# A change to a kernel

A Trainium2 kernel in raw Bass. Each change is traced through the code before it is run; then its result is given, and at the end why.

## The inputs

The reference program's inputs, by name, type and shape:

~~~text
x: float32 [8, 128, 128]
cond_1024: float32 [8, 128]
ctx_1024: float32 [8, 120, 128]
L0_xcond_w_ada: float32 [128, 1152]
L0_xcond_b_ada: float32 [1152]
L0_xcond_w_qkv: float32 [128, 384]
L0_xcond_b_qkv: float32 [384]
L0_xcond_w_so: float32 [128, 128]
L0_xcond_b_so: float32 [128]
L0_xcond_w_q: float32 [128, 128]
L0_xcond_b_q: float32 [128]
L0_xcond_w_kv: float32 [128, 256]
L0_xcond_b_kv: float32 [256]
L0_xcond_w_co: float32 [128, 128]
L0_xcond_b_co: float32 [128]
L0_xcond_w_m1: float32 [128, 1024]
L0_xcond_b_m1: float32 [1024]
L0_xcond_w_m2: float32 [512, 128]
L0_xcond_b_m2: float32 [128]
L1_xcond_W_mod: float32 [128, 768]
L1_xcond_b_mod: float32 [768]
L1_xcond_W_qkv: float32 [128, 384]
L1_xcond_b_qkv: float32 [384]
L1_xcond_W_proj: float32 [128, 128]
L1_xcond_b_proj: float32 [128]
L1_xcond_W_qc: float32 [128, 128]
L1_xcond_b_qc: float32 [128]
L1_xcond_W_kvc: float32 [128, 256]
L1_xcond_b_kvc: float32 [256]
L1_xcond_W_cproj: float32 [128, 128]
L1_xcond_b_cproj: float32 [128]
L1_xcond_W_mlp1: float32 [128, 512]
L1_xcond_b_mlp1: float32 [512]
L1_xcond_W_mlp2: float32 [512, 128]
L1_xcond_b_mlp2: float32 [128]
L2_xcond_Wq: float32 [128, 128]
L2_xcond_bq: float32 [128]
L2_xcond_Wkv: float32 [128, 256]
L2_xcond_bkv: float32 [256]
L2_xcond_Wp: float32 [128, 128]
L2_xcond_bp: float32 [128]
L2_xcond_Wss_q: float32 [128, 256]
L2_xcond_bss_q: float32 [256]
L2_xcond_Wss_kv: float32 [128, 256]
L2_xcond_bss_kv: float32 [256]
L3_xcond_ln1_w: float32 [256, 128]
L3_xcond_ln1_b: float32 [256]
L3_xcond_ln2_w: float32 [256, 128]
L3_xcond_ln2_b: float32 [256]
L3_xcond_ln3_w: float32 [256, 128]
L3_xcond_ln3_b: float32 [256]
L3_xcond_qkv_w: float32 [384, 128]
L3_xcond_sa_out_w: float32 [128, 128]
L3_xcond_q_w: float32 [128, 128]
L3_xcond_k_w: float32 [128, 128]
L3_xcond_v_w: float32 [128, 128]
L3_xcond_ca_out_w: float32 [128, 128]
L3_xcond_ffn_w1: float32 [512, 128]
L3_xcond_ffn_b1: float32 [512]
L3_xcond_ffn_w2: float32 [128, 512]
L3_xcond_ffn_b2: float32 [128]
~~~

## The kernel

This version passes the check below. Parts that the changes do not touch are left out, as marked.

~~~python
from contextlib import ExitStack
import numpy as np
import concourse.bass as bass
from concourse import mybir
F32 = mybir.dt.float32
BF16 = mybir.dt.bfloat16
ALU = mybir.AluOpType
ACT = mybir.ActivationFunctionType
AX = mybir.AxisListType.X
B, L, C, LC = 8, 128, 128, 120
H = 16
D = C // H
G = 4
J = H // G
SHIFT = 32
HID = 512
CH = HID // C
SCALE = float(D) ** -0.5
S = H // 2
R = 2 * D
PARTS = 3
Q_SLOTS = [(0, 3, 2), (0, 2, 1)]
K_SLOTS = [(0, 1, 3), (1, 1, 3), (2, 1, 2)]
TAKEN = -3.0e38
MODS = ["L0a", "L0c", "L0m", "L1a", "L1m", "L2q", "L2kv", "L31", "L32", "L33"]
# ... lines 26 to 31 stand in the diff
        self.ctx, self.rope, self.bias, self.gate, self.act = ctx, rope, bias, gate, act
        self.attn = kind != "mlp"
        self.keys = LC if ctx is not None else L
BLOCKS = [
    Blk("soft", "sa0", mod=0, windows=2, gate=0),
    Blk("topk", "xa0", mod=1, ctx=0, gate=1),
    Blk("mlp", "ml0", mod=2, gate=2, act=ACT.Silu),
    Blk("soft", "sa1", mod=3, gate=3),
    Blk("soft", "xa1", ctx=1),
    Blk("mlp", "ml1", mod=4, gate=4, act=ACT.Gelu_apprx_tanh),
    Blk("soft", "xa2", mod=5, eps=1e-5, ctx=2),
    Blk("soft", "sa3", mod=7, eps=1e-5, rope=True, bias=False),
    Blk("soft", "xa3", mod=8, eps=1e-5, ctx=0, rope=True, bias=False),
# ... lines 45 to 50 stand in the diff
for _k in BLOCKS:
    for _w, _n in ((("q", C), ("k", C), ("qr", C * _k.rope), ("kr", C * _k.rope), ("v", C), ("o", C)) if _k.attn
                   else (("w1", HID * (2 if _k.act == ACT.Silu else 1)), ("w2", HID))):
        if _n:
            WCOL[_k.name, _w] = _at
            _at += _n
WTOT = _at
WSPLIT = [WCOL["xa0", "q"], WCOL["ml0", "w1"], WCOL["sa1", "q"], WCOL["xa2", "q"], WTOT]
# ... lines 59 to 68 left out
CTOT = 642
def build(nc, x, cond_t, ctx_n, ctx_t, wmod, bmod, wts, bias, consts, out, scratch):
    with ExitStack() as ctx:
        def sb(name, shape, dt=F32):
            return ctx.enter_context(nc.sbuf_tensor(name, shape, dt))
        def sem(name):
            return ctx.enter_context(nc.semaphore(name))
        def sems(name, n=G):
            return [sem(f"{name}{i}") for i in range(n)]
        bank_a = [ctx.enter_context(nc.psum_tensor(f"bank_a{i}", [128, 512], F32)) for i in range(2)]
        bank_b = [ctx.enter_context(nc.psum_tensor(f"bank_b{i}", [128, 512], F32)) for i in range(2)]
        bank_o = ctx.enter_context(nc.psum_tensor("bank_o", [128, 512], F32))
        bank_p = ctx.enter_context(nc.psum_tensor("bank_p", [128, 512], F32))
        bank_f = ctx.enter_context(nc.psum_tensor("bank_f", [128, 512], F32))
        bank_m = ctx.enter_context(nc.psum_tensor("bank_m", [128, 512], F32))
# ... lines 84 to 86 left out
        c_sb = sb("c_sb", [128, CTOT])
        wmod_sb = sb("wmod_sb", [128, NVEC * C])
        bmod_sb = sb("bmod_sb", [128, NVEC])
        cond_sb = sb("cond_sb", [128, B])
        scond_sb = sb("scond_sb", [128, B])
        mods = sb("mods", [128, NVEC * B])
        bprime = sb("bprime", [128, NBLK])
        gbias = sb("gbias", [128, GATED * B])
        ctxn_sb = sb("ctxn_sb", [LC, B * C])
        ctx_sb = [sb(f"ctx_sb{i}", [128, B * LC]) for i in range(3)]
        cstat = sb("cstat", [LC, B * 6])
        cmv = sb("cmv", [LC, B * 2])
        ceps = sb("ceps", [LC, 2 * B])
        crstd = sb("crstd", [LC, 2 * B])
        cnorm = sb("cnorm", [LC, 2 * B * C])
# ... lines 102 to 114 left out
        qk = [sb(f"qk{i}", [128, 2 * L]) for i in range(2)]
        ropec = sb("ropec", [128, 2 * L])
        ropes = sb("ropes", [128, 2 * L])
# ... lines 118 to 131 left out
        on = sb("on", [128, C])
        ont = sb("ont", [128, L])
        yt = sb("yt", [128, L])
        top = sb("top", [128, H * 16])
        nbias = sb("nbias", [128, H])
        s3 = sb("s3", [128, H * LC])
        ex = sb("ex", [128, H * LC])
        pn = sb("pn", [128, H * LC])
        act = [sb(f"act{i}", [128, HID]) for i in range(2)]
        hid = [sb(f"hid{i}", [128, HID]) for i in range(2)]
        x_in, w_in, small_in, wmod_in, ctx_in = sem("x_in"), sems("w_in", 5), sem("small_in"), sem("wmod_in"), sem("ctx_in")
        silu_c, consts_made, pads_zero, pads_made = sem("silu_c"), sem("consts_made"), sem("pads_zero"), sem("pads_made")
        mods_mm, mods_add, mods_made, bp_mm, bp_made = (
            sem("mods_mm"), sem("mods_add"), sem("mods_made"), sem("bp_mm"), sem("bp_made"))
        gb_made = sem("gb_made")
        c_stat, c_aggr, c_eps, c_rstd, c_norm, c_tr, c_out = (
            sem("c_stat"), sem("c_aggr"), sem("c_eps"), sem("c_rstd"), sem("c_norm"), sem("c_tr"), sem("c_out"))
        st_done, aggr_done, eps_done, rstd_done, xn_done = (
            sem("st_done"), sem("aggr_done"), sem("eps_done"), sem("rstd_done"), sem("xn_done"))
        xnt_done, ht_done, qkp_done, proj_done = sem("xnt_done"), sem("ht_done"), sem("qkp_done"), sem("proj_done")
        ph_done, pr_done, pm_done, parts_done = sem("ph_done"), sem("pr_done"), sem("pm_done"), sem("parts_done")
        parts_out, q_in, k_in = sems("parts_out", 2), sems("q_in", 2), sems("k_in", 2)
        ctx_copied, ropec_done, ropes_done = sem("ctx_copied"), sem("ropec_done"), sem("ropes_done")
        qk_done, v_done, qbd_done = sem("qk_done"), sem("v_done"), sem("qbd_done")
        a_done, a_free = sems("a_done"), sems("a_free")
        m1_done, r1_done, m2_done, mparts_done = sem("m1_done"), sem("r1_done"), sem("m2_done"), sem("mparts_done")
        mpt_done, mt_done = sem("mpt_done"), sem("mt_done")
        t8_done, tmr_done, t16_done, s3_done, mask_done, p_done = (
            sems("t8_done"), sems("tmr_done"), sems("t16_done"), sems("s3_done"), sems("mask_done"), sems("p_done"))
        b_done, pt_done, pv_done = sems("b_done"), sems("pt_done"), sems("pv_done", G - 1)
        o_done, o_free = sem("o_done"), sem("o_free")
        otn_done, rec_done, on_done, ont_done, ontc_done = (
            sem("otn_done"), sem("rec_done"), sem("on_done"), sem("ont_done"), sem("ontc_done"))
        y_done, yt_done, yb_done, xadd_done = sem("y_done"), sem("yt_done"), sem("yb_done"), sem("xadd_done")
        act_done, hid_done = sem("act_done"), sem("hid_done")
        stored = sem("stored")
# ... lines 168 to 173 left out
        def attn_(n):
            return before(n, "soft", "topk")
        def soft_(n):
            return before(n, "soft")
        def topk_(n):
            return before(n, "topk")
# ... lines 180 to 183 left out
        def rope_(n):
            return B * sum(k.rope for k in BLOCKS[:n])
        class At:
# ... lines 187 to 201 left out
            def wait(self, semaphore, base, back=0, carry=None):
                count = self.count(base, back)
                if carry and self.i is not None:
                    self.eng.wait_ge(*carry)
                self.wait_count(semaphore, count)
            def count(self, base, back=0):
                return self.value(1, base + 1 - back)
            def wait_count(self, semaphore, count):
                if self.i is not None or count > 0:
                    self.eng.wait_ge(semaphore, count)
            def wait_dma(self, semaphores, base, dmas, back=0):
                self.wait_count(semaphores[self.u], self.count_dma(base, dmas, back))
            def count_dma(self, base, dmas, back=0):
                unit = 16 * dmas
                return self.value(unit // 2, unit * (base // 2 + 1 - back // 2) - unit // 2 * self.u)
# ... lines 217 to 233 stand in the diff
                        step(*(At(eng, n, c + d, i, held) for d in near))
                for c in (5, 6, 7):
                    step(*(fixed(n, c + d) for d in near))
            step(fixed(NBLK, -1), None, None, None, None)
        def w(k, what, n=C, at=0):
            c = WCOL[k.name, what] + at
            return w_sb[:, c:c + n]
        def bcol(k, what, at=0):
            c = BCOL[k.name, what] + at
# ... lines 243 to 248 left out
            return t[:].rearrange("f (q t) -> f q t", q=2)
        block = ctx.enter_context(nc.Block())
        @block.sync
        def _(sp):
            sp.dma_start(cond_sb[:], cond_t).then_inc(small_in, 16)
# ... lines 254 to 260 stand in the diff
            for s, hi in zip(w_in[1:], WSPLIT[1:]):
                lo = WSPLIT[w_in.index(s) - 1]
                sp.dma_start(w_sb[:, lo:hi], wts[:, lo:hi]).then_inc(s, 16)
            part_of = [scratch[u].rearrange("q p f t -> f (q p) t") for u in range(2)]
            def parts_to_slots(a):
                if not a.k.attn:
                    return
                u, base = a.u, attn_(a.n)
                made, used = a.count(base), a.count(base, 2)
                out = a.count_dma(base, 1)
                q_read, k_read = a.count_dma(base, len(Q_SLOTS), 2), a.count_dma(base, len(K_SLOTS), 2)
                a.wait_count(parts_done, made)
                a.wait_count(q_in[u], q_read)
                a.wait_count(k_in[u], k_read)
                sp.dma_start(part_of[u], parts[u][:].rearrange("f (qp t) -> f qp t", t=L)).then_inc(parts_out[u], 16)
                a.wait_count(parts_out[u], out)
                for i, (tensor, slots, sem_in) in enumerate(((qst[u], Q_SLOTS, q_in[u]), (kst[u], K_SLOTS, k_in[u]))):
                    a.wait_count((qbd_done, b_done[G - 1])[i], used)
                    at = 0
                    for first, n, times in slots:
                        src = scratch[u][i, first:first + n].rearrange("p (r s) t -> (p r) (s t)", s=S)
                        if times > 1:
                            src = src[None].broadcast_to([times, n * R, S * L])
                        sp.dma_start(tensor[at:at + n * times * R, :], src).then_inc(sem_in, 16)
                        at += n * times * R
            pipeline(sp, lambda done, now, nxt, aft, far: parts_to_slots(aft) if aft is not None else None)
            for b in range(B):
                sp.wait_ge(xadd_done, xadd_(NBLK - 1) + b + 1)
                sp.dma_start(out[b, SHIFT:L, :], x_sb[0:L - SHIFT, b * C:(b + 1) * C]).then_inc(stored, 16)
                sp.dma_start(out[b, 0:SHIFT, :], x_sb[L - SHIFT:L, b * C:(b + 1) * C]).then_inc(stored, 16)
            sp.wait_ge(stored, 2 * 16 * B)
        @block.gpsimd
        def _(pool):
# ... lines 294 to 305 left out
            for wd in range(2):
                for j in range(J):
                    for t in vwin[wd]:
                        last = nc.gpsimd.memset(
                            t[64 * wd:64 * wd + 64, :].rearrange("p (g r) -> p g r", g=G)[:, :, 64 * j + 32 + j:64 * j + 33 + j], 1.0)
            last.then_inc(pads_made, 1)
            pool.wait_ge(pads_made, 1)
            def context():
                pool.wait_ge(c_aggr, 1)
                var = cmv[:].rearrange("p (b t) -> p b t", t=2)[:, :, 1]
                for e, eps in enumerate((1e-6, 1e-5)):
                    last = nc.gpsimd.tensor_scalar(ceps[:, e * B:(e + 1) * B], var, eps, None, ALU.add)
# ... lines 318 to 323 stand in the diff
                a.wait(xn_done, all_(a.n), 2, carry=(pads_made, 1))
                nc.gpsimd.tensor_scalar(vareps[:, u:u + 1], mv[:, 2 * u + 1:2 * u + 2], a.k.eps, None, ALU.add).then_inc(eps_done, 1)
                a.wait(eps_done, all_(a.n))
                nc.gpsimd.tensor_tensor(rstd[:, u:u + 1], vareps[:, u:u + 1], half_neg[:, 0:1], ALU.pow).then_inc(rstd_done, 1)
            def context_of(a):
                if a.k.ctx is None:
                    return
                if a.k.ctx and a.first:
                    pool.wait_ge(c_out, 10)
                if a.k.ctx == 0 and a.first:
# ... lines 334 to 347 stand in the diff
                u = a.u
                a.wait(pm_done, attn_(a.n))
                nc.gpsimd.tensor_tensor(part(parts[u], 2), both(pres[u]), part(parts[u], 1), ALU.subtract).then_inc(parts_done, 1)
            def keep_top(a):
                if a.k.kind != "topk":
                    return
                for g in range(G):
                    cols = slice(g * J * LC, (g + 1) * J * LC)
                    a.wait(s3_done[g], topk_(a.n), carry=(pads_made, 1))
                    nc.gpsimd.tensor_scalar(s3[:, cols], s3[:, cols], TAKEN, None, ALU.is_le).then_inc(mask_done[g], 1)
                    a.wait(mask_done[g], topk_(a.n))
                    a.wait(a_free[g], attn_(a.n))
                    a.wait(b_done[g], attn_(a.n), 1)
                    nc.gpsimd.tensor_tensor(pn[:, cols], ex[:, cols], s3[:, cols], ALU.mult).then_inc(p_done[g], 1)
            def step(done, now, nxt, aft, far):
# ... lines 363 to 369 stand in the diff
                if nxt is not None:
                    keep_top(nxt)
            pipeline(pool, step, context)
        @block.scalar
        def _(sc):
            sc.dma_start(x_sb[0:L - SHIFT, :].rearrange("p (b c) -> p b c", b=B), x[:, SHIFT:L, :].rearrange("b t c -> t b c")).then_inc(x_in, 16)
            sc.dma_start(x_sb[L - SHIFT:L, :].rearrange("p (b c) -> p b c", b=B), x[:, 0:SHIFT, :].rearrange("b t c -> t b c")).then_inc(x_in, 16)
            sc.dma_start(w_sb[:, 0:WSPLIT[0]], wts[:, 0:WSPLIT[0]]).then_inc(w_in[0], 16)
            sc.wait_ge(small_in, 64)
            nc.scalar.activation(scond_sb[:], cond_sb[:], ACT.Silu).then_inc(silu_c, 1)
            sc.wait_ge(mods_made, 1)
            sc.preload_act_table(ACT.Exp)
# ... lines 382 to 394 stand in the diff
                a.wait(xnt_done, all_(a.n))
                a.wait(proj_done, all_(a.n), 2)
                if a.k.mod is None:
                    nc.scalar.activation(ht[a.u][:], bank_p[:, 0:L], ACT.Copy).then_inc(ht_done, 1)
                else:
                    nc.scalar.activation(ht[a.u][:], bank_p[:, 0:L], ACT.Identity, bias=mods[:, a.one((NMOD + a.k.mod) * B)],
                                         scale=mods[:, a.one(a.k.mod * B)]).then_inc(ht_done, 1)
            def qk_out(a):
                if not a.k.attn or a.k.rope:
                    return
                u, n, k = a.u, a.k.keys, a.k
                a.wait(qkp_done, attn_(a.n))
                a.wait(parts_done, attn_(a.n), 2)
                if a.first and a.n == 0:
                    sc.wait_ge(pads_made, 1)
                nc.scalar.activation(qk[u][:, 0:L], bank_p[:, 0:L], ACT.Identity, bias=bcol(k, "q"))
                nc.scalar.activation(qk[u][:, L:L + n], bank_p[:, L:L + n], ACT.Identity, bias=bcol(k, "k")).then_inc(qk_done, 1)
            def high_part(a):
                if not a.k.attn:
                    return
                u, base = a.u, attn_(a.n)
                a.wait(qk_done, base)
                a.wait_dma(parts_out, base, 1, 2)
                nc.scalar.activation(part(parts[u], 0), both(qk[u]), ACT.Copy).then_inc(ph_done, 1)
            def v_out(a):
# ... lines 420 to 424 left out
                for wd in range(k.windows):
                    rows = slice(64 * wd, 64 * wd + 64) if k.windows == 2 else slice(0, n)
# ... lines 427 to 431 left out
                last.then_inc(v_done, 1)
            def maxima_out(a):
                if a.k.kind != "soft":
                    return
                a.wait(mpt_done, soft_(a.n))
                a.wait(b_done[G - 1], attn_(a.n), 1)
                nc.scalar.activation(mt[0:3 * H, :], bank_m[0:3 * H, 0:L // 2].bitcast(BF16), ACT.Copy).then_inc(mt_done, 1)
            def weights_out(a, g):
                a.wait(b_done[g], attn_(a.n))
                if g == 1:
                    a.wait(o_done, all_(a.n), 1)
                else:
                    a.wait(pv_done[g - 2 if g else 2], attn_(a.n), 0 if g else 1)
                if a.k.kind == "soft":
                    n, q = (128, 64) if a.k.windows == 2 else (a.k.keys, L)
# ... lines 447 to 463 stand in the diff
                u, k = a.u, a.k
                a.wait(proj_done, all_(a.n))
                a.wait(o_done, all_(a.n), 2)
                for c in range(CH):
                    last = nc.scalar.activation(act[u][:, c * L:(c + 1) * L], bank_b[u][:, c * L:(c + 1) * L], k.act, bias=bcol(k, "b1", c))
                last.then_inc(act_done, 1)
            def gated(a, dst, src):
                k = a.k
                if k.gate is not None:
                    return nc.scalar.activation(dst, src, ACT.Identity, bias=gbias[:, a.one(k.gate * B)],
                                                scale=mods[:, a.one((2 * NMOD + k.gate) * B)])
# ... lines 475 to 477 left out
            def result_out(a):
                a.wait(o_done, all_(a.n))
                if a.k.attn:
                    a.wait(otn_done, attn_(a.n), 1)
                    nc.scalar.activation(ot[:], bank_o[:, 0:2 * L], ACT.Copy).then_inc(o_free, 1)
                else:
                    a.wait(yb_done, all_(a.n), 1)
                    gated(a, yt[:], bank_o[:, 0:L]).then_inc(o_free, 1)
            def heads_out(a):
                if not a.k.attn:
                    return
                a.wait(ont_done, attn_(a.n))
                nc.scalar.activation(ont[:], bank_f[:, 0:L], ACT.Copy).then_inc(ontc_done, 1)
            def branch_out(a):
                if not a.k.attn:
                    return
                a.wait(y_done, attn_(a.n))
                gated(a, yt[:], bank_f[:, 0:L]).then_inc(yt_done, 1)
            def step(done, now, nxt, aft, far):
                attn = now is not None and now.k.attn
                if aft is not None:
                    modulate(aft)
                if aft is not None:
                    qk_out(aft)
                if attn:
# ... lines 503 to 558 stand in the diff
                    a.wait(xadd_done, xadd_(a.n - 1))
                a.wait(rstd_done, all_(a.n), 2)
                nc.vector.bn_stats(stat[:, 6 * u:6 * u + 6], x_sb[:, a.span(C)]).then_inc(st_done, 1)
                a.wait(st_done, all_(a.n), carry=(x_in, 32))
                nc.vector.bn_aggr(mv[:, 2 * u:2 * u + 2], stat[:, 6 * u:6 * u + 6]).then_inc(aggr_done, 1)
            def normalise(a):
# ... lines 565 to 567 left out
                nc.vector.tensor_scalar(xn[u][:], x_sb[:, a.span(C)], mv[:, 2 * u:2 * u + 1], rstd[:, u:u + 1],
                                        ALU.subtract, ALU.mult).then_inc(xn_done, 1)
            def rotate(a):
                if not (a.k.attn and a.k.rope):
                    return
                u, n, base = a.u, a.k.keys, rope_(a.n)
                parts = [(0, L, "cos", "sin")]
                parts.append((L, n, "cosc", "sinc") if a.k.ctx is not None else (L, n, "cos", "sin"))
                a.wait(qkp_done, attn_(a.n))
                a.wait(qk_done, attn_(a.n), 1)
                for at, m, c, s in parts:
                    last = nc.vector.tensor_tensor(ropec[:, at:at + m], bank_p[:, at:at + m], c_sb[:, CCOL[c]:CCOL[c] + m], ALU.mult)
                last.then_inc(ropec_done, 1)
# ... lines 581 to 586 stand in the diff
                u, base = a.u, attn_(a.n)
                a.wait(ph_done, base)
                a.wait(parts_done, base, 2)
                nc.vector.tensor_tensor(both(pres[u]), both(qk[u]), part(parts[u], 0), ALU.subtract).then_inc(pr_done, 1)
                a.wait(pr_done, base)
                nc.vector.tensor_copy(part(parts[u], 1), both(pres[u])).then_inc(pm_done, 1)
            def spread(a):
# ... lines 594 to 596 left out
                a.wait_dma(q_in, attn_(a.n), len(Q_SLOTS))
                a.wait(b_done[G - 1], attn_(a.n), 2)
# ... lines 599 to 601 left out
            def maximum(a, g):
                n = L // a.k.windows if a.k.ctx is None else LC
                a.wait(a_done[g], attn_(a.n))
                a.wait(mparts_done, soft_(a.n), 1)
                nc.vector.tensor_reduce(nmax[:, g * J:(g + 1) * J], heads4(bank_a[g % 2][:, 0:J * n], n), AX, ALU.max,
                                        negate=True).then_inc(a_free[g], 1)
            def split(a):
                base = soft_(a.n)
                for g in range(G):
                    a.wait(a_free[g], attn_(a.n))
                a.wait(mpt_done, base, 1)
                nc.vector.tensor_copy(mparts[:, 0:H], nmax[:]).then_inc(m1_done, 1)
                a.wait(m1_done, base)
                nc.vector.tensor_tensor(mres[:], nmax[:], mparts[:, 0:H], ALU.subtract).then_inc(r1_done, 1)
                a.wait(r1_done, base)
                nc.vector.tensor_copy(mparts[:, H:2 * H], mres[:]).then_inc(m2_done, 1)
                a.wait(m2_done, base)
                nc.vector.tensor_tensor(mparts[:, 2 * H:3 * H], mres[:], mparts[:, H:2 * H], ALU.subtract).then_inc(mparts_done, 1)
            def take_top(a, g):
                base = topk_(a.n)
                heads = range(g * J, (g + 1) * J)
                a.wait(a_done[g], attn_(a.n), carry=(x_in, 32))
                a.wait(p_done[g], base, 1, carry=(x_in, 32))
# ... lines 625 to 627 left out
                a.wait(t8_done[g], base)
# ... lines 629 to 633 left out
                last.then_inc(tmr_done[g], 1)
                a.wait(tmr_done[g], base, carry=(x_in, 32))
# ... lines 636 to 638 left out
                a.wait(t16_done[g], base, carry=(x_in, 32))
# ... lines 640 to 648 left out
            def divide(a):
                if not a.k.attn:
                    return
                a.wait(otn_done, attn_(a.n))
                f = bank_f[:, 0:4 * 64].rearrange("p (g r) -> p g r", g=G)
                nc.vector.reciprocal(rec[:].rearrange("p (g j) -> p g j", g=G), f[:, :, 32:36]).then_inc(rec_done, 1)
                a.wait(rec_done, attn_(a.n))
                nc.vector.tensor_tensor(
                    on[:].rearrange("p (g j d) -> p g j d", g=G, j=J), f[:, :, 0:32].rearrange("p g (j d) -> p g j d", d=D),
                    rec[:].rearrange("p (g j) -> p g j", g=G)[:, :, :, None].broadcast_to([128, G, J, D]), ALU.mult).then_inc(on_done, 1)
            def add(a):
                a.wait(yb_done, all_(a.n))
                nc.vector.tensor_tensor(x_sb[:, a.span(C)], x_sb[:, a.span(C)], bank_f[:, 0:C], ALU.add).then_inc(xadd_done, 1)
# ... lines 662 to 671 left out
            def attention_biases():
                ve.wait_ge(bp_mm, 1)
# ... lines 674 to 679 left out
                ve.wait_ge(bp_made, 1)
                for n, k in enumerate(BLOCKS):
                    if k.gate is not None:
                        gate = mods[:, (2 * NMOD + k.gate) * B:(2 * NMOD + k.gate + 1) * B]
                        last = nc.vector.tensor_scalar(gbias[:, k.gate * B:(k.gate + 1) * B], gate, bprime[:, n:n + 1], None, ALU.mult)
                last.then_inc(gb_made, 1)
            def step(done, now, nxt, aft, far):
                if now is not None and now.first and now.n == 0:
                    attention_biases()
                if far is not None:
                    stats(far)
                if done is not None:
                    divide(done)
                top = nxt is not None and nxt.k.kind == "topk"
# ... lines 694 to 701 stand in the diff
                if far is not None:
                    normalise(far)
                if nxt is not None:
                    if not top:
# ... lines 706 to 744 stand in the diff
                pe.wait_ge(bp_made, 1)
            def transpose_x(a):
                a.wait(xn_done, all_(a.n))
                a.wait(ht_done, all_(a.n), 1)
                if a.first:
                    if a.n and BLOCKS[a.n - 1].attn:
                        pe.wait_ge(qk_done, attn_(a.n))
                elif a.k.attn:
                    a.wait(qk_done, attn_(a.n), 1)
                nc.tensor.transpose(bank_p[:, 0:L], xn[a.u][:], ident).then_inc(xnt_done, 1)
            def project_qk(a):
# ... lines 756 to 761 left out
                src = cslot[u][:, 0:n] if k.ctx is not None else ht[u][:]
                last = nc.tensor.matmul(bank_p[:, 0:L], w(k, "q"), ht[u][:], start=True, stop=True)
                last = nc.tensor.matmul(bank_p[:, L:L + n], w(k, "k"), src, start=True, stop=True)
                if k.rope:
                    nc.tensor.matmul(bank_p[:, 256:256 + L], w(k, "qr"), ht[u][:], start=True, stop=True)
                    last = nc.tensor.matmul(bank_p[:, 384:384 + n], w(k, "kr"), src, start=True, stop=True)
                last.then_inc(qkp_done, 1)
            def project_v(a):
                if not a.k.attn:
                    return
                u, k, n = a.u, a.k, a.k.keys
# ... lines 773 to 778 stand in the diff
                    a.wait(mt_done, soft_(a.n), 1)
                nc.tensor.matmul(bank_m[0:n, 128:256], src, w(k, "v"), start=True, stop=True).then_inc(proj_done, 1)
            def scores_by_row(a, g):
                u, k = a.u, a.k
                nw = k.windows
                n = L // nw if k.ctx is None else LC
                if g == 0:
                    a.wait(qbd_done, attn_(a.n))
                    a.wait_dma(k_in, attn_(a.n), len(K_SLOTS))
                if a.first and g == 0 and a.n and BLOCKS[a.n - 1].act == ACT.Silu:
                    pe.wait_ge(hid_done, mlp_(a.n))
                a.wait(a_free[g - 2], attn_(a.n), 0 if g >= 2 else 1)
                for wd in range(nw):
                    rows = slice(64 * wd, 64 * wd + 64) if nw == 2 else slice(0, L)
                    for j in range(J):
                        s, hj = g * 2 + j // 2, j % 2
                        last = nc.tensor.matmul(
                            bank_a[g % 2][rows, j * n:(j + 1) * n], qbd[u][:, (hj * S + s) * L + rows.start:(hj * S + s) * L + rows.stop],
                            kst[u][:, s * L + wd * n:s * L + wd * n + n], start=True, stop=True)
                last.then_inc(a_done[g], 1)
            def maxima_in(a):
                if a.k.kind != "soft":
                    return
                a.wait(mparts_done, soft_(a.n), carry=(consts_made, 1))
                a.wait(v_done, attn_(a.n), carry=(consts_made, 1))
                nc.tensor.transpose(bank_m[0:3 * H, 0:L // 2].bitcast(BF16), mparts[:], identb[:]).then_inc(mpt_done, 1)
            def scores_by_key(a, g):
                u, k = a.u, a.k
                bank = bank_b[g % 2]
                if a.first and g < 2 and a.n and not BLOCKS[a.n - 1].attn:
                    pe.wait_ge(act_done, mlp_(a.n))
                a.wait(pt_done[g - 2], attn_(a.n), 0 if g >= 2 else 1)
                if k.kind == "topk":
                    a.wait(p_done[g], topk_(a.n))
# ... lines 813 to 819 left out
                for wd in range(nw):
                    for s in (2 * g, 2 * g + 1):
                        queries = qbd[u][:].rearrange("p (j s t) -> p j s t", j=2, s=S)[:, :, s, wd * q:(wd + 1) * q]
                        at = s % 2 * 2 * q
                        nc.tensor.matmul(bank[n * wd:n * wd + n, at:at + 2 * q], kst[u][:, s * L + n * wd:s * L + n * wd + n], queries,
                                         start=s == 2 * g, stop=False, skip_group_check=True)
            def less_maxima(a, g):
# ... lines 827 to 831 left out
                if g == 0:
                    a.wait(mt_done, soft_(a.n), carry=(consts_made, 1))
# ... lines 834 to 839 left out
            def weigh(a, g):
# ... lines 841 to 843 left out
                a.wait(pt_done[g], attn_(a.n))
                if g == 0:
                    a.wait(v_done, attn_(a.n))
                    a.wait(o_free, all_(a.n), 1)
                out_rows = slice(64 * (g % 2), 64 * (g % 2) + 64)
                for wd in range(k.windows):
                    at = g // 2 * L + wd * q
# ... lines 851 to 874 left out
            def branch_back(a):
# ... lines 876 to 880 left out
                nc.tensor.transpose(bank_f[:, 0:C], yt[:], ident).then_inc(yb_done, 1)
            def hidden(a):
# ... lines 883 to 889 left out
                if a.i is None and a.c < 2 and BLOCKS[a.n - 1].attn:
                    pe.wait_ge(pt_done[2 + u], attn_(a.n))
                    pe.wait_ge(a_free[2 + u], attn_(a.n))
# ... lines 893 to 898 left out
            def down(a):
# ... lines 900 to 904 left out
                src = hid[u] if k.act == ACT.Silu else act[u]
# ... lines 906 to 909 left out
            def step(done, now, nxt, aft, far):
                attn = now is not None and now.k.attn
                rows = nxt is not None and nxt.k.attn
                top = rows and nxt.k.kind == "topk"
# ... lines 914 to 945 left out
                if rows and not top:
                    scores_by_row(nxt, 0)
                if attn:
                    weigh(now, 1)
                if done is not None:
                    project_out(done)
                if rows and not top:
                    scores_by_row(nxt, 1)
# ... lines 954 to 977 stand in the diff
    p = np.arange(128)
    c[:, 0:128] = np.eye(128)
    c[p, CCOL["headmask"] + p % R // D] = 1.0
    r = np.arange(3 * H)
    c[r, CCOL["sel"] + r % H] = 1.0
    half = D // 2
    inv = (1.0 / np.float32(10000.0) ** (np.arange(half, dtype=np.float32) / np.float32(half))).astype(np.float32)
    feature = FEATURES % D
    sign = np.where(feature < half, -1.0, 1.0).astype(np.float32)[:, None]
# ... lines 987 to 991 left out
def kernel(**inputs):
    import concourse.bacc as bacc
    from concourse.bass_utils import run_bass_kernel_spmd
    a = {k: np.asarray(v) for k, v in inputs.items()}
    def l0(s): return a["L0_xcond_" + s]
    def l1(s): return a["L1_xcond_" + s]
    def l2(s): return a["L2_xcond_" + s]
    def l3(s): return a["L3_xcond_" + s]
    def cut(m, i): return m[..., i * C:(i + 1) * C]
    ada, mod, l2q, l2k = (l0("w_ada"), l0("b_ada")), (l1("W_mod"), l1("b_mod")), (l2("Wss_q"), l2("bss_q")), (l2("Wss_kv"), l2("bss_kv"))
    l3n = [(l3(f"ln{i}_w").T, l3(f"ln{i}_b")) for i in (1, 2, 3)]
# ... lines 1003 to 1009 stand in the diff
    def cols(v): return list(v.reshape(-1, C))
    def biases(v, n):
        return [u[FEATURES] if i < n else u for i, u in enumerate(cols(v))]
    def spread(m, n, extra=slice(None)):
        return np.concatenate([cut(m, i)[:, extra][:, FEATURES] if i < n else cut(m, i) for i in range(m.shape[1] // C)], axis=1)
# ... lines 1015 to 1049 left out
~~~

## The check

Each version is built for the chip and then run in the instruction-level simulator with its race detector on. The run must end, and the outputs must be finite and agree with the reference within bounds. A version can fail by a data race, a semaphore race, a deadlock, NaN or inf, wrong values, a read of memory that it has not written, or a refusal by the build. The simulator fills memory that was never written with NaN and refuses most reads of bytes that still belong to an earlier tile.

## Change 1, to the kernel above

~~~diff
--- before.py
+++ after.py
@@ -26,6 +26,8 @@
 GATED = 5
 NMOD = len(MODS)
 NVEC = 2 * NMOD + GATED
+FIRST = [0, NMOD, 2 * NMOD]
+VECS = FIRST + [v for v in range(NVEC) if v not in FIRST]
 class Blk:
     def __init__(self, kind, name, mod=None, eps=1e-6, windows=1, ctx=None, rope=False, bias=True, gate=None, act=None):
         self.kind, self.name, self.mod, self.eps, self.windows = kind, name, mod, eps, windows
@@ -45,6 +47,7 @@
     Blk("mlp", "ml3", mod=9, eps=1e-5, act=ACT.Gelu),
 ]
 NBLK = len(BLOCKS)
+FIRST_MLP = [k.attn for k in BLOCKS].index(False)
 BIASED = [n for n, k in enumerate(BLOCKS) if k.bias and k.attn]
 WCOL = {}
 _at = 0
@@ -217,17 +220,19 @@
             @property
             def first(self):
                 return self.i is None and self.c == 0
-        def pipeline(eng, step, context=None):
+        def pipeline(eng, step, early=None, late=None):
             def fixed(n, c):
                 n, c = n + c // B, c % B
                 return At(eng, n, c) if 0 <= n < NBLK else None
             near = (-1, 0, 1, 2, 3)
             for c in (-3, -2, -1):
                 step(*(fixed(0, c + d) for d in near))
-                if c == -2 and context is not None:
-                    context()
+                if c == -2 and early:
+                    early()
             for n in range(NBLK):
                 step(*(fixed(n, d) for d in near))
+                if n == FIRST_MLP and late:
+                    late()
                 with eng.Fori(0, 2) as i:
                     for c in (1, 2):
                         held = {}
@@ -254,7 +259,9 @@
             sp.dma_start(bmod_sb[:], bmod).then_inc(small_in, 16)
             sp.dma_start(b_sb[:], bias).then_inc(small_in, 16)
             sp.dma_start(c_sb[:], consts).then_inc(small_in, 16)
-            sp.dma_start(wmod_sb[:], wmod).then_inc(wmod_in, 16)
+            cut = len(FIRST) * C
+            sp.dma_start(wmod_sb[:, 0:cut], wmod[:, 0:cut]).then_inc(wmod_in, 16)
+            sp.dma_start(wmod_sb[:, cut:], wmod[:, cut:]).then_inc(wmod_in, 16)
             sp.dma_start(ctx_sb[0][:], ctx_t).then_inc(ctx_in, 16)
             sp.dma_start(ctxn_sb[:].rearrange("p (b c) -> p b c", b=B), ctx_n.rearrange("b s c -> s b c")).then_inc(ctx_in, 16)
             lo = 0
@@ -318,6 +325,13 @@
                 last.then_inc(c_eps, 1)
                 pool.wait_ge(c_eps, 1)
                 nc.gpsimd.tensor_tensor(crstd[:], ceps[:], half_neg[0:LC, :], ALU.pow).then_inc(c_rstd, 1)
+                pool.wait_ge(c_rstd, 1)
+                for e in range(2):
+                    for b in range(B):
+                        last = nc.gpsimd.tensor_scalar(
+                            cnorm[:, (e * B + b) * C:(e * B + b + 1) * C], ctxn_sb[:, b * C:(b + 1) * C], cmv[:, 2 * b:2 * b + 1],
+                            crstd[:, e * B + b:e * B + b + 1], ALU.subtract, ALU.mult)
+                    last.then_inc(c_norm, 1)
             def rstd_of(a):
                 u = a.u
                 a.wait(aggr_done, all_(a.n), carry=(pads_made, 1))
@@ -334,14 +348,6 @@
                     pool.wait_ge(ctx_in, 32)
                 a.wait(proj_done, all_(a.n), 2)
                 nc.gpsimd.tensor_copy(cslot[a.u][:], ctx_sb[a.k.ctx][:, a.span(LC)]).then_inc(ctx_copied, 1)
-            def rotated(a):
-                if not (a.k.attn and a.k.rope):
-                    return
-                n, base = L + a.k.keys, rope_(a.n)
-                a.wait(ropec_done, base)
-                a.wait(ropes_done, base)
-                a.wait(parts_done, attn_(a.n), 2)
-                nc.gpsimd.tensor_tensor(qk[a.u][:, 0:n], ropec[:, 0:n], ropes[:, 0:n], ALU.add).then_inc(qk_done, 1)
             def low_part(a):
                 if not a.k.attn:
                     return
@@ -363,7 +369,6 @@
                 if far is not None:
                     rstd_of(far)
                 if aft is not None:
-                    rotated(aft)
                     low_part(aft)
                 if far is not None:
                     context_of(far)
@@ -382,13 +387,13 @@
             def context():
                 for i in range(2):
                     sc.wait_ge(c_tr, i + 1)
-                    nc.scalar.activation(ctx_sb[1][:, i * 4 * LC:(i + 1) * 4 * LC], bank_b[i][:, 0:4 * LC], ACT.Copy).then_inc(c_out, 1)
+                    nc.scalar.activation(ctx_sb[1][:, i * 4 * LC:(i + 1) * 4 * LC], bank_m[:, 0:4 * LC], ACT.Copy).then_inc(c_out, 1)
                 kv = MODS.index("L2kv")
                 for b in range(B):
                     if b % 4 == 0:
                         sc.wait_ge(c_tr, 3 + b // 4)
                     nc.scalar.activation(
-                        ctx_sb[2][:, b * LC:(b + 1) * LC], (bank_o, bank_f)[b // 4][:, b % 4 * LC:(b % 4 + 1) * LC], ACT.Identity,
+                        ctx_sb[2][:, b * LC:(b + 1) * LC], bank_m[:, b % 4 * LC:(b % 4 + 1) * LC], ACT.Identity,
                         bias=mods[:, (NMOD + kv) * B + b:(NMOD + kv) * B + b + 1],
                         scale=mods[:, kv * B + b:kv * B + b + 1]).then_inc(c_out, 1)
             def modulate(a):
@@ -447,17 +452,14 @@
                     nc.scalar.activation(pt[g % 2][0:n, 0:J * q], bank_b[g % 2][0:n, 0:J * q], ACT.Exp, scale=SCALE).then_inc(pt_done[g], 1)
                 else:
                     nc.scalar.activation(pt[g % 2][0:LC, :], bank_b[g % 2][0:LC, :], ACT.Copy).then_inc(pt_done[g], 1)
-            def top_exp(a):
-                if a.k.kind != "topk":
-                    return
-                for g in range(G):
-                    a.wait(tmr_done[g], topk_(a.n))
-                    a.wait(p_done[g], topk_(a.n), 1)
-                    for j in range(J):
-                        h = g * J + j
-                        last = nc.scalar.activation(ex[:, h * LC:(h + 1) * LC], bank_a[g % 2][:, j * LC:(j + 1) * LC], ACT.Exp,
-                                                    bias=nbias[:, h:h + 1], scale=SCALE)
-                    last.then_inc(a_free[g], 1)
+            def top_exp(a, g):
+                a.wait(tmr_done[g], topk_(a.n))
+                a.wait(p_done[g], topk_(a.n), 1)
+                for j in range(J):
+                    h = g * J + j
+                    last = nc.scalar.activation(ex[:, h * LC:(h + 1) * LC], bank_a[g % 2][:, j * LC:(j + 1) * LC], ACT.Exp,
+                                                bias=nbias[:, h:h + 1], scale=SCALE)
+                last.then_inc(a_free[g], 1)
             def hidden_out(a):
                 if a.k.attn:
                     return
@@ -503,56 +505,68 @@
                     maxima_out(now)
                 if aft is not None:
                     high_part(aft)
+                top = nxt is not None and nxt.k.kind == "topk"
                 if attn:
                     weights_out(now, 0)
                 if nxt is not None:
                     v_out(nxt)
                 if attn:
                     weights_out(now, 1)
+                if top:
+                    top_exp(nxt, 0)
                 if done is not None:
                     heads_out(done)
                 if attn:
                     weights_out(now, 2)
                 if done is not None:
                     branch_out(done)
+                if top:
+                    top_exp(nxt, 1)
                 if attn:
                     weights_out(now, 3)
                 if now is not None:
                     result_out(now)
                     if now.first and now.n == 0:
+                        sc.wait_ge(mods_made, 2)
                         sc.wait_ge(gb_made, 1)
+                if top:
+                    top_exp(nxt, 2)
+                    top_exp(nxt, 3)
                 if nxt is not None:
-                    top_exp(nxt)
                     hidden_out(nxt)
-            pipeline(sc, step, context)
+            pipeline(sc, step, late=context)
         @block.vector
         def _(ve):
             ve.wait_ge(small_in, 64)
             nc.vector.tensor_copy(identb[:], ident)
             nc.vector.tensor_copy(sel[:].rearrange("p (h n) -> p h n", h=H), selcol[:, :, None].broadcast_to([128, H, 128])).then_inc(consts_made, 1)
+            ve.wait_ge(ctx_in, 32)
+            for b in range(B):
+                last = nc.vector.bn_stats(cstat[:, 6 * b:6 * b + 6], ctxn_sb[:, b * C:(b + 1) * C])
+            last.then_inc(c_stat, 1)
+            ve.wait_ge(c_stat, 1)
+            for b in range(B):
+                last = nc.vector.bn_aggr(cmv[:, 2 * b:2 * b + 2], cstat[:, 6 * b:6 * b + 6])
+            last.then_inc(c_aggr, 1)
+            def add_biases(bank, lo, hi):
+                return nc.vector.tensor_tensor(
+                    mods[:, lo * B:hi * B].rearrange("p (v b) -> p v b", b=B), bank[:, lo * B:hi * B].rearrange("p (v b) -> p v b", b=B),
+                    bmod_sb[:, lo:hi, None].broadcast_to([128, hi - lo, B]), ALU.add)
             ve.wait_ge(mods_mm, 1)
-            nc.vector.tensor_tensor(mods[:].rearrange("p (v b) -> p v b", b=B), bank_p[:, 0:NVEC * B].rearrange("p (v b) -> p v b", b=B),
-                                    bmod_sb[:, :, None].broadcast_to([128, NVEC, B]), ALU.add).then_inc(mods_add, 1)
+            for v in FIRST:
+                last = add_biases(bank_p, v, v + 1)
+            last.then_inc(mods_add, 1)
             ve.wait_ge(mods_add, 1)
-            nc.vector.tensor_scalar(mods[:, 0:NMOD * B], mods[:, 0:NMOD * B], 1.0, None, ALU.add).then_inc(mods_made, 1)
+            nc.vector.tensor_scalar(mods[:, 0:B], mods[:, 0:B], 1.0, None, ALU.add).then_inc(mods_made, 1)
             ve.wait_ge(x_in, 32)
             nc.vector.tensor_copy(rec[:, 0:1], ident[:, 0:1]).then_inc(xadd_done, 1)
-            def context():
-                ve.wait_ge(ctx_in, 32)
-                for b in range(B):
-                    last = nc.vector.bn_stats(cstat[:, 6 * b:6 * b + 6], ctxn_sb[:, b * C:(b + 1) * C])
-                last.then_inc(c_stat, 1)
-                ve.wait_ge(c_stat, 1)
-                for b in range(B):
-                    last = nc.vector.bn_aggr(cmv[:, 2 * b:2 * b + 2], cstat[:, 6 * b:6 * b + 6])
-                last.then_inc(c_aggr, 1)
-                ve.wait_ge(c_rstd, 1)
-                for e in range(2):
-                    for b in range(B):
-                        last = nc.vector.tensor_scalar(
-                            cnorm[:, (e * B + b) * C:(e * B + b + 1) * C], ctxn_sb[:, b * C:(b + 1) * C], cmv[:, 2 * b:2 * b + 1],
-                            crstd[:, e * B + b:e * B + b + 1], ALU.subtract, ALU.mult)
-                    last.then_inc(c_norm, 1)
+            def other_modulations():
+                ve.wait_ge(mods_mm, 2)
+                for lo, hi in ((1, NMOD), (NMOD + 1, 2 * NMOD), (2 * NMOD + 1, NVEC)):
+                    last = add_biases(bank_o, lo, hi)
+                last.then_inc(mods_add, 1)
+                ve.wait_ge(mods_add, 2)
+                nc.vector.tensor_scalar(mods[:, B:NMOD * B], mods[:, B:NMOD * B], 1.0, None, ALU.add).then_inc(mods_made, 1)
             def stats(a):
                 u = a.u
                 if a.n:
@@ -581,6 +595,10 @@
                 for at, m, c, s in parts:
                     last = nc.vector.tensor_tensor(ropes[:, at:at + m], bank_p[:, 256 + at:256 + at + m], c_sb[:, CCOL[s]:CCOL[s] + m], ALU.mult)
                 last.then_inc(ropes_done, 1)
+                a.wait(ropec_done, base)
+                a.wait(ropes_done, base)
+                a.wait(parts_done, attn_(a.n), 2)
+                nc.vector.tensor_tensor(qk[u][:, 0:L + n], ropec[:, 0:L + n], ropes[:, 0:L + n], ALU.add).then_inc(qk_done, 1)
             def split_qk(a):
                 if not a.k.attn:
                     return
@@ -694,8 +712,6 @@
                 if top:
                     spread(nxt)
                     row_stage(nxt, 0)
-                    if done is not None:
-                        add(done)
                 if aft is not None:
                     rotate(aft)
                     split_qk(aft)
@@ -706,39 +722,48 @@
                         spread(nxt)
                     for g in range(1 if top else 0, G):
                         row_stage(nxt, g)
-                        if g == 1 and done is not None and not top:
+                        if g == 1 and done is not None:
                             add(done)
                     if nxt.k.kind == "soft":
                         split(nxt)
                     hidden_gate(nxt)
                 elif done is not None:
                     add(done)
-            pipeline(ve, step, context)
+            pipeline(ve, step, other_modulations)
         @block.tensor
         def _(pe):
+            def modulations(vecs, bank):
+                for v in vecs:
+                    m = v % NMOD if v < 2 * NMOD else v - 2 * NMOD
+                    src = cond_sb if MODS[m].startswith("L3") else scond_sb
+                    at = VECS.index(v) * C
+                    last = nc.tensor.matmul(bank[:, v * B:(v + 1) * B], wmod_sb[:, at:at + C], src[:], start=True, stop=True)
+                last.then_inc(mods_mm, 1)
             pe.wait_ge(wmod_in, 16)
             pe.wait_ge(silu_c, 1)
-            for v in range(NVEC):
-                m = v % NMOD if v < 2 * NMOD else v - 2 * NMOD
-                src = cond_sb if MODS[m].startswith("L3") else scond_sb
-                last = nc.tensor.matmul(bank_p[:, v * B:(v + 1) * B], wmod_sb[:, v * C:(v + 1) * C], src[:], start=True, stop=True)
-            last.then_inc(mods_mm, 1)
+            modulations(FIRST, bank_p)
             pe.wait_ge(w_in[0], 16)
             pe.wait_ge(mods_made, 1)
             pe.wait_ge(consts_made, 1)
+            def other_modulations():
+                pe.wait_ge(wmod_in, 32)
+                modulations(VECS[len(FIRST):], bank_o)
             def context():
+                n = FIRST_MLP
+                pe.wait_ge(v_done, attn_(n))
+                pe.wait_ge(mt_done, soft_(n))
                 for i in range(4):
-                    if i % 2 == 0:
-                        pe.wait_ge(c_norm, i // 2 + 1)
-                    bank = (bank_b[0], bank_b[1], bank_o, bank_f)[i]
+                    pe.wait_ge(c_norm, i // 2 + 1)
+                    if i:
+                        pe.wait_ge(c_out, (0, 1, 2, 6)[i])
                     for r in range(4):
                         at = (4 * i + r) * C
-                        last = nc.tensor.transpose(bank[:, r * LC:(r + 1) * LC], cnorm[:, at:at + C], c_sb[0:LC, 0:LC])
+                        last = nc.tensor.transpose(bank_m[:, r * LC:(r + 1) * LC], cnorm[:, at:at + C], c_sb[0:LC, 0:LC])
                     last.then_inc(c_tr, 1)
             def rest_of_setup():
                 for s in w_in[1:]:
                     pe.wait_ge(s, 16)
-                pe.wait_ge(c_out, 10)
+                pe.wait_ge(mods_made, 2)
                 for i, n in enumerate(BIASED):
                     last = nc.tensor.matmul(bank_f[:, i:i + 1], w(BLOCKS[n], "o"), bcol(BLOCKS[n], "v"), start=True, stop=True)
                 last.then_inc(bp_mm, 1)
@@ -773,6 +798,8 @@
                 src = cslot[u][:, 0:n] if k.ctx is not None else ht[u][:]
                 a.wait(v_done, attn_(a.n), 1)
                 if a.first:
+                    if a.n == FIRST_MLP + 1:
+                        pe.wait_ge(c_out, 10)
                     if a.n:
                         pe.wait_ge(mt_done, soft_(a.n))
                 elif k.kind == "soft":
@@ -954,24 +981,19 @@
                 if attn:
                     scores_by_key(now, 3)
                     less_maxima(now, 3)
-                early = rows and not top
-                if early:
+                if rows:
                     scores_by_row(nxt, 2)
                 if done is not None:
                     branch_back(done)
                 if attn:
                     weigh(now, 2)
-                if early:
+                if rows:
                     scores_by_row(nxt, 3)
                 if attn:
                     weigh(now, 3)
-                if rows:
-                    if not early:
-                        scores_by_row(nxt, 2)
-                        scores_by_row(nxt, 3)
-                elif nxt is not None:
+                if nxt is not None and not rows:
                     hidden(nxt)
-            pipeline(pe, step, context)
+            pipeline(pe, step, other_modulations, context)
 FEATURES = np.array([D * (2 * s + r // D) + r % D for r in range(R) for s in range(S)])
 def shape_constants():
     c = np.zeros((128, CTOT), np.float32)
@@ -1003,7 +1025,8 @@
     scales = [(ada, 1), (ada, 4), (ada, 7), (mod, 1), (mod, 4), (l2q, 0), (l2k, 0)] + [(m, 0) for m in l3n]
     shifts = [(ada, 0), (ada, 3), (ada, 6), (mod, 0), (mod, 3), (l2q, 1), (l2k, 1)] + [(m, 1) for m in l3n]
     gates = [(ada, 2), (ada, 5), (ada, 8), (mod, 2), (mod, 5)]
-    wmod = np.concatenate([cut(m[0], i) for m, i in scales + shifts + gates], axis=1)
+    vectors = scales + shifts + gates
+    wmod = np.concatenate([cut(vectors[v][0][0], vectors[v][1]) for v in VECS], axis=1)
     bmod = np.stack([cut(m[1], i) for m, i in scales + shifts + gates], axis=1)
     swap = (np.arange(C) // D) * D + (np.arange(C) + D // 2) % D
     def down(m): return m.reshape(CH, C, C).transpose(1, 0, 2).reshape(C, HID)
~~~

### Trace

1. The hunks in diff order.
 - Constants: `FIRST = [0, 10, 20]`, `VECS` (a permutation of 25 vectors) and `FIRST_MLP`, which is 2.
 - `pipeline`: takes hooks `early` (after c = -2) and `late` (after the first step of block 2).
 - sync: `wmod_sb` is loaded by two DMAs, both on `wmod_in`.
 - gpsimd: makes `cnorm` and increments `c_norm`; loses `rotated`.
 - scalar: `context` reads `bank_m` instead of four banks and runs late; `top_exp` is split per group and interleaved; a wait `mods_made` >= 2 is added.
 - vector: context statistics move to the top; modulation sums are split in two (`bank_p`, then `bank_o`); the `rotate` add into `qk` moves here; `add(done)` for top-k moves.
 - tensor: modulations are split; `context` uses `bank_m`; `project_v` waits `c_out` >= 10 at block 3; `scores_by_row(nxt, 2)` and `(nxt, 3)` move up for top-k.
 - host: `wmod` columns are reordered by `VECS`.

2. Weight layout. The host concatenates `vectors[v]` for v in `VECS`; the matmul reads `at = VECS.index(v) * C`, and `bmod` stays in v order with output at `v * B`. The orders agree. `FIRST` occupies columns 0:384, which equals `cut`; the other 22 vectors occupy 384:3200. The local `cut` in the sync function is an integer in its own scope. No mismatch here.

3. The split load. Sync issues
`sp.dma_start(wmod_sb[:, 0:cut], wmod[:, 0:cut]).then_inc(wmod_in, 16)`
`sp.dma_start(wmod_sb[:, cut:], wmod[:, cut:]).then_inc(wmod_in, 16)`
with no wait between. The tensor queue runs `pe.wait_ge(wmod_in, 16)`, then `modulations(FIRST, bank_p)`, which reads columns 0:384. Can the value 16 be reached while the first DMA is unfinished? Each DMA covers 128 partitions, so each is spread over 16 engines, each posting +1. Engine 0 may post for both DMAs while engine 9 has posted for neither: 15 from the first plus 1 from the second makes 16. The Trainium skill's DMA page says exactly this: with two DMAs in flight on one semaphore, a wait for the first 16 can pass before the first transfer has landed, because early completions of the next fill the count; it also says completion is not FIFO per issuing engine.

4. Does another wait close it? The next one is `pe.wait_ge(silu_c, 1)`. It follows `sc.wait_ge(small_in, 64)` on scalar, which covers the four small loads, not `wmod_sb`. The later `wmod_in` >= 32 is sound but comes after the first matmuls. Of the other printed multi-DMA semaphores, `small_in` (64), `x_in` (32) and `ctx_in` (32) are awaited at their total. The weights use a separate `w_in[i]` per DMA. The per-slot `q_in` and `k_in` are counted in whole groups, and a new group is issued only after the earlier total. Only `wmod_in` >= 16 is a partial wait with both transfers outstanding. The suspicion stays open and is a fault.

5. Modulation chain. `mods_mm` goes 1 then 2, both from the tensor queue, whose matmuls complete in order. Vector waits 1, sums vectors 0, 10 and 20 from `bank_p`, waits `mods_add` 1, and adds 1.0 to `mods[:, 0:B]`. The second part sums 1..9, 11..19 and 21..24 from `bank_o`, then adds 1.0 over columns 8:80. All 25 are covered once. Scalar's block 0 `modulate` reads vectors 0 and 10 after `mods_made` >= 1. Before the later gates it waits `mods_made` >= 2 and `gb_made`. `bank_o` is next written by `weigh`; `rest_of_setup` waits `mods_made` >= 2, though its call site is in left-out lines.

6. Context statistics. Vector waits `ctx_in` 32, then `c_stat`, then posts `c_aggr`. Pool waits `c_aggr`, `c_eps` and `c_rstd`, and then normalises from `ctxn_sb`, `cmv` and `crstd`, all SBUF, so gpsimd may read them. `ctxn_sb` is ordered by vector's `ctx_in` wait through `c_aggr`. `c_norm` reaches 1 after eight ops and 2 after sixteen. Each core works on its own partitions, so the per-partition scalars stay in the same core, and the waits exist anyway. This closes at `pool.wait_ge(c_rstd, 1)`.

7. Late context in `bank_m`. The tensor queue waits `v_done` >= 16 and `mt_done` >= 8: the two attention blocks before block 2, of which one is soft. That drains earlier `bank_m` readers. For i = 0..3 it waits for `c_out` of none, 1, 2 and 6. Scalar posts 1, 2 after the two bulk copies, and 3..6 after four copies of `ctx_sb[2]`, so each reuse follows its last reader. Scalar waits `c_tr` 1, 2, 3, 4. No cycle: `c_norm` comes from pool, which ran it early. The next `bank_m` writer is `project_v` at block 3, guarded by `c_out` >= 10. Pool's copies for nonzero contexts also wait 10.

8. `top_exp` interleaving. Is there a cycle? `scores_by_row(nxt, 2)` needs `a_free[0]`, posted by `top_exp(nxt, 0)` after `weights_out(now, 1)`, which needs `tmr_done[0]` from vector's `row_stage(nxt, 0)`, early in that step. `branch_back(done)` follows it and needs `yt_done`, posted by `branch_out`, which is placed before `top_exp(nxt, 1)`. Vector runs row stage 1 before `add(done)`, so `tmr_done[1]` does not depend on `yb_done`. `scores_by_row(nxt, 3)` needs `a_free[1]`, which follows. Row stages 2 and 3 come after `add`, and `top_exp` 2 and 3 after `result_out(now)`; `weigh(now, 3)` does not wait for them. No cycle appears in printed lines.

9. Rotation. Vector waits `ropec_done`, `ropes_done` and `parts_done` two items back before writing `qk`, the same three counts as the removed pool block, and posts the same `qk_done`. `low_part` for two items back sits in an earlier pool step, so `parts_done` arrives. Operands are SBUF. This closes at `a.wait(ropes_done, base)`.

10. Weighing. Everything but step 3 closes on printed lines. The `wmod_in` >= 16 wait can be met by a mixture of increments from two unordered DMAs, at the very start of the run. The read behind it could then meet unwritten weights, but the wait itself is the fault and comes first. It rests on the semaphore rule and needs no particular data. Expected: the race detector reports the `wmod_in` wait as a semaphore race.

Verdict before the run: it fails with a semaphore race (chance of passing: 6 in 100).

### Result

The version failed with a semaphore race.

~~~text
SemaphoreRace: PE (I-7702) waits for semaphore $107 wmod_in >= 16, which can be met by SP (I-56) (incremented it to 16) and also by SP (I-57) (incremented it to 32): on hardware the wait may pass after either.
~~~

## Trying a fix

Step 3 found this fault: the PE wait `wmod_in` >= 16 can be met by SP's I-56 or I-57, the two halves of `wmod_sb`. The first wait needs a count that only the first load raises, so each load gets its own semaphore, as `w_in` already does.

~~~diff
--- before.py
+++ after.py
@@ -143,5 +143,5 @@
         act = [sb(f"act{i}", [128, HID]) for i in range(2)]
         hid = [sb(f"hid{i}", [128, HID]) for i in range(2)]
-        x_in, w_in, small_in, wmod_in, ctx_in = sem("x_in"), sems("w_in", 5), sem("small_in"), sem("wmod_in"), sem("ctx_in")
+        x_in, w_in, small_in, wmod_in, ctx_in = sem("x_in"), sems("w_in", 5), sem("small_in"), sems("wmod_in", 2), sem("ctx_in")
         silu_c, consts_made, pads_zero, pads_made = sem("silu_c"), sem("consts_made"), sem("pads_zero"), sem("pads_made")
         mods_mm, mods_add, mods_made, bp_mm, bp_made = (
@@ -261,6 +261,6 @@
             sp.dma_start(c_sb[:], consts).then_inc(small_in, 16)
             cut = len(FIRST) * C
-            sp.dma_start(wmod_sb[:, 0:cut], wmod[:, 0:cut]).then_inc(wmod_in, 16)
-            sp.dma_start(wmod_sb[:, cut:], wmod[:, cut:]).then_inc(wmod_in, 16)
+            sp.dma_start(wmod_sb[:, 0:cut], wmod[:, 0:cut]).then_inc(wmod_in[0], 16)
+            sp.dma_start(wmod_sb[:, cut:], wmod[:, cut:]).then_inc(wmod_in[1], 16)
             sp.dma_start(ctx_sb[0][:], ctx_t).then_inc(ctx_in, 16)
             sp.dma_start(ctxn_sb[:].rearrange("p (b c) -> p b c", b=B), ctx_n.rearrange("b s c -> s b c")).then_inc(ctx_in, 16)
@@ -740,5 +740,5 @@
                     last = nc.tensor.matmul(bank[:, v * B:(v + 1) * B], wmod_sb[:, at:at + C], src[:], start=True, stop=True)
                 last.then_inc(mods_mm, 1)
-            pe.wait_ge(wmod_in, 16)
+            pe.wait_ge(wmod_in[0], 16)
             pe.wait_ge(silu_c, 1)
             modulations(FIRST, bank_p)
@@ -747,5 +747,5 @@
             pe.wait_ge(consts_made, 1)
             def other_modulations():
-                pe.wait_ge(wmod_in, 32)
+                pe.wait_ge(wmod_in[1], 16)
                 modulations(VECS[len(FIRST):], bank_o)
             def context():
~~~

Each wait now asks for the full 16 of one DMA, and the second half is awaited before `modulations(VECS[len(FIRST):], bank_o)` reads it. One more semaphore is used; the printed list comes to 114, well under 256. The remaining risk is a fault that the early stop hid, in the late `bank_m` context, the reuse of `bank_o` or the interleaved `top_exp`, where parts of the order rest on left-out lines. The printed waits there appear to hold, so a pass is likely. Chance of passing: 83 in 100.

The patched version passed the check.

The pass confirms that the patch cures the fault: each wait asks for the full 16 of its own DMA, and both halves of the split load stay. It gives up no overlap. The forecast's "the printed list comes to 114" is the count before the patch; after it the list holds 115. The patched version was not run on a chip.

## Why change 1 failed

The deciding rule is on the Trainium skill's DMA page: two DMAs in flight on one semaphore can fill a wait before the earlier one has landed. Before the change one DMA fed `wmod_in`, so 16 meant that all of it had landed. That page reports stale reads of this kind measured on trn2, so on a chip the first matmuls may read weights that have not arrived. This kernel on a chip: not run.

The trace in hindsight. The trace's forecast was right. Step 3 decided it, and step 4 held in showing that `silu_c` gives the first weights no cover and that `small_in`, `x_in` and `ctx_in` are awaited at their totals.

Step 10 said too much in "Everything but step 3 closes on printed lines", since step 5 had itself pointed to a call site that is left out.

Step 5 rested partly on the unprinted call site of `rest_of_setup`, and step 8 on printed lines of `step` with parts left out. The patched version differs from the failing one only in `wmod_in`, so its pass shows that the simulator found no fault in what steps 5 to 9 examined: the split modulations, the context statistics, the `bank_m` reuse, the `top_exp` order and the rotation. No second fault appeared.

To carry over. When one load is split into several DMAs on one semaphore so that a consumer can start after the first, check every wait below the total. Such a wait is sound only if each increment that it does not count is ordered after the wait, or after the increments that it counts. Where neither holds, as with two loads in flight together, give each DMA that is awaited alone its own semaphore.
